# A change to a kernel

A Trainium2 kernel in Tile for eight cores. Each change is traced through the code before it is run; then its result is given, and at the end why.

## The reference

~~~python
import numpy as np
import jax
import jax.numpy as jnp
def _softmax(x, axis=-1):
    return jax.nn.softmax(x, axis=axis)
def _gelu(x):
    return jax.nn.gelu(x, approximate=True)
def _silu(x):
    return jax.nn.silu(x)
def _sigmoid(x):
    return jax.nn.sigmoid(x)
def _layernorm(x, axis=-1, eps=1e-05):
    m = jnp.mean(x, axis=axis, keepdims=True)
    v = jnp.var(x, axis=axis, keepdims=True)
    return (x - m) / jnp.sqrt(v + eps)
def _scatter_add(tgt, idx, src, axis=0):
    return tgt.at[idx].add(src)
def _segment_sum(src, seg, n):
    return jax.ops.segment_sum(src, seg, n)
kernel_name = 'mk_adj_preln_d2_adj_r2_608ef7'
def setup_float32(seed: int=0):
    np.random.seed(seed)
    _w = jnp.asarray
    def _rec_inputs():
        import jax
        import jax.numpy as jnp
        _gk = jax.random.key(0)
        x = -0.0002928 + 1 * jax.random.normal(jax.random.fold_in(_gk, 1), (4096, 256), jnp.float32)
        _a = jax.random.bernoulli(jax.random.fold_in(_gk, 2), 0.000976562, (4096, 4096))
        _a = jnp.logical_or(_a, jnp.swapaxes(_a, -1, -2))
        _a = jnp.logical_or(_a, jnp.eye(4096, dtype=bool))
        _af = _a.astype(jnp.float32)
        adj = _af
        return (x, adj)
    x, adj = _rec_inputs()
    def _L0_gnn_setup():
        import jax, jax.numpy as jnp
        import numpy as np
        N = 4096
        D = 256
        L = 2
        NEG_SLOPE = 0.01
        def _gat_layer(x, W, adj):
            proj = x @ W
            Wh, Ws = jnp.split(proj, 2, axis=-1)
            scores = Wh @ Ws.T
            a = jax.nn.softmax(scores, axis=-1) * adj
            out = a @ Wh
            out = out + x
            return jax.nn.leaky_relu(out, NEG_SLOPE)
        key = jax.random.key(0)
        k1, k2, k3 = jax.random.split(key, 3)
        inputs = jax.random.normal(k1, (N, D), dtype=jnp.float32)
        adj = jax.random.randint(k2, (N, N), 0, 2).astype(jnp.float32)
        W_stack = jax.random.normal(k3, (L, D, 2 * D), dtype=jnp.float32) * (1.0 / np.sqrt(D))
        return {'inputs': inputs, 'adj': adj, 'W_stack': W_stack}
    _L0_gnn_all = _L0_gnn_setup()
    _L0_gnn_in = {k: v for k, v in _L0_gnn_all.items() if k in ('W_stack',)}
    del _L0_gnn_all
    def _L1_gnn_setup():
        import jax, jax.numpy as jnp
        import numpy as np
        N = 4096
        IN_C = 256
        OUT_C = 256
        key = jax.random.key(0)
        k1, k2, k3 = jax.random.split(key, 3)
        adj_matrix = jax.random.uniform(k1, (N, N), dtype=jnp.float32)
        x = jax.random.uniform(k2, (N, IN_C), dtype=jnp.float32)
        weight = jax.random.uniform(k3, (IN_C, OUT_C), dtype=jnp.float32) / 4 - 0.125
        return {'x': x, 'adj_matrix': adj_matrix, 'weight': weight}
    _L1_gnn_all = _L1_gnn_setup()
    _L1_gnn_in = {k: v for k, v in _L1_gnn_all.items() if k in ('weight',)}
    del _L1_gnn_all
    return {'x': x, 'adj': adj, 'L0_gnn_W_stack': _L0_gnn_in['W_stack'], 'L1_gnn_weight': _L1_gnn_in['weight']}
def reference_float32(x, adj, L0_gnn_W_stack, L1_gnn_weight):
    import jax
    import jax.numpy as jnp
    def _L0_gnn_ref(inputs, adj, W_stack):
        import jax, jax.numpy as jnp
        import numpy as np
        N = 4096
        D = 256
        L = 2
        NEG_SLOPE = 0.01
        def _gat_layer(x, W, adj):
            proj = x @ W
            Wh, Ws = jnp.split(proj, 2, axis=-1)
            scores = Wh @ Ws.T
            a = jax.nn.softmax(scores, axis=-1) * adj
            out = a @ Wh
            out = out + x
            return jax.nn.leaky_relu(out, NEG_SLOPE)
        x = inputs
        for l in range(W_stack.shape[0]):
            x = _gat_layer(x, W_stack[l], adj)
        return x
    def _L1_gnn_ref(x, adj_matrix, weight):
        import jax, jax.numpy as jnp
        import numpy as np
        N = 4096
        IN_C = 256
        OUT_C = 256
        n = adj_matrix.shape[0]
        deg = jnp.sum(adj_matrix, axis=1)
        dinv = (deg + 1.0) ** (-0.5)
        aug = dinv[:, None] * (adj_matrix + jnp.eye(n, dtype=adj_matrix.dtype)) * dinv[None, :]
        return jax.nn.relu(aug @ x @ weight)
    h = jnp.maximum(_layernorm(x, axis=-1), 0.0)
    x = x + _L0_gnn_ref(h, adj, L0_gnn_W_stack)
    h = jnp.maximum(_layernorm(x, axis=-1), 0.0)
    x = x + _L1_gnn_ref(h, adj, L1_gnn_weight)
    return x
_drawn_inputs = setup_float32
def setup_float32(seed=0):
    import zlib
    import numpy as np
    out = dict(_drawn_inputs(seed))
    spreads = {}
    factors = {'L0_gnn_W_stack': 3.848}
    for name, (base, spread) in spreads.items():
        noise = np.random.default_rng([zlib.crc32(name.encode()), seed]).standard_normal(out[name].shape)
        drawn = base * np.exp(spread * noise) if base else spread * noise
        out[name] = jnp.asarray(drawn.astype(out[name].dtype))
    for name, factor in factors.items():
        out[name] = (out[name] * factor).astype(out[name].dtype)
    return out
def setup_inputs():
    return {k: jnp.asarray(v).astype(jnp.bfloat16) for k, v in setup_float32(0).items()}
def reference(**inputs):
    out = reference_float32(**{k: v.astype(jnp.float32) for k, v in inputs.items()})
    return jax.tree.map(lambda v: v.astype(jnp.bfloat16), out)
~~~

## The kernel

This version passes the check below.

~~~python
from contextlib import ExitStack
import concourse.bass as bass
import concourse.tile as tile
from concourse import mybir
BF = mybir.dt.bfloat16
HF = mybir.dt.float16
F32 = mybir.dt.float32
AF = mybir.ActivationFunctionType
ALU = mybir.AluOpType
AX = mybir.AxisListType
ET = mybir.EngineType
N, D, R, T = 4096, 256, 8, 4
P = 128
EPS = 1e-5
SLOPE = 0.01
def input_shard_spec():
    rows = (("core_a", "core_b", "hbm"), None)
    return {"x": rows, "adj": rows}
def kernel(tc, ins, outs):
    nc = tc.nc
    out = outs[0]
    with ExitStack() as es_:
        pool = lambda name, bufs: es_.enter_context(tc.sbuf_pool(name=name, bufs=bufs))
        pspool = lambda name, bufs: es_.enter_context(tc.psum_pool(name=name, bufs=bufs))
        const, keep, work, ework = pool("const", 1), pool("keep", 1), pool("work", 2), pool("ework", 3)
        adjp, small = pool("adjp", 3), pool("small", 3)
        ps_s, ps_t, ps_o, ps_m = pspool("ps_s", 4), pspool("ps_t", 2), pspool("ps_o", 1), pspool("ps_m", 1)
        kv = [[keep.tile([P, R, 512], HF, name=f"kv{l}_{c}") for c in range(T)] for l in range(2)]
        gg = [keep.tile([P, R, D], HF, name=f"gg{c}") for c in range(T)]
        og = [keep.tile([P, R, D], BF, name=f"og{c}") for c in range(T)]
        cc = es_.enter_context(tc.collective(
            replica_groups=[list(range(R))], shared_outs=[a[:] for a in (*kv[0], *kv[1], *gg, *og)], sems=16,
        ))
        es_.enter_context(tc.manual_schedule(engines={ET.PE, ET.DVE, ET.Activation, ET.Pool, ET.SP}))
        nc.scalar.preload_act_table_set("natural_log_exp_and_others")
        x0 = keep.tile([P, T, D], BF, name="x0")
        nc.sync.dma_start(out=x0[:], in_=ins["x"].rearrange("(t p) d -> p t d", p=P))
        wst = [const.tile([P, 2, 512], BF, name=f"wst{l}") for l in range(2)]
        wv = ins["L0_gnn_W_stack"].rearrange("l (k p) e -> l p k e", p=P)
        nc.sync.dma_start(out=wst[0][:], in_=wv[0])
        adj = [None] * T
        def load_adj(t):
            adj[t] = adjp.tile([P, N], BF, name="adj")
            nc.sync.dma_start(out=adj[t][:], in_=ins["adj"][t * P:(t + 1) * P, :])
        load_adj(0)
        zw = const.tile([P, 512], BF, name="zw")
        nc.vector.memset(zw[:], 0.0)
        ident = const.tile([P, P], BF, name="ident")
        nc.gpsimd.memset(ident[:], 0.0)
        nc.gpsimd.affine_select(
            out=ident[:], in_=ident[:], compare_op=ALU.not_equal, fill=1.0, base=0,
            pattern=[[-1, P]], channel_multiplier=1,
        )
        identh = const.tile([P, P], HF, name="identh")
        nc.vector.tensor_copy(identh[:], ident[:])
        eps_t = const.tile([P, 1], F32, name="eps_t")
        nc.vector.memset(eps_t[:], EPS)
        warm = ps_m.tile([P, 512], F32, name="misc")
        for _ in range(12):
            nc.tensor.matmul(warm[:], zw[:, 0:P], zw[:], start=True, stop=True)
        at = [[keep.tile([P, R, P], BF, name=f"at{t}_{c}") for c in range(T)] for t in range(T)]
        resid = [[keep.tile([P, D], HF, name=f"res{l}_{t}") for t in range(T)] for l in range(2)]
        xr = [keep.tile([P, D], F32, name=f"xr{t}") for t in range(T)]
        qt = [[keep.tile([P, 2, P], HF, name=f"qt{l}_{t}") for t in range(T)] for l in range(2)]
        gown = [keep.tile([P, D], HF, name=f"gown{t}") for t in range(T)]
        dinv = keep.tile([P, T], F32, name="dinv")
        ldinv = keep.tile([P, T], F32, name="ldinv")
        deg = keep.tile([P, T], F32, name="deg")
        def ln_scale(srcs, extra=None):
            n = len(srcs)
            mv = small.tile([P, n, 2], F32, name=f"ln_mv{n}")
            for i, src in enumerate(srcs):
                st = small.tile([P, 6], F32, name="ln_st")
                nc.vector.bn_stats(out=st[:], in_=src)
                nc.vector.bn_aggr(out=mv[:, i, :], in_=st[:])
            lv = small.tile([P, n], F32, name=f"ln_lv{n}")
            nc.scalar.activation(out=lv[:], in_=mv[:, :, 1], func=AF.Ln, bias=eps_t[:])
            sc = small.tile([P, n], F32, name=f"ln_sc{n}")
            nc.scalar.activation(out=sc[:], in_=lv[:], func=AF.Exp, scale=-0.5)
            if extra is not None:
                sc2 = small.tile([P, n], F32, name="ln_sc2")
                nc.vector.tensor_tensor(out=sc2[:], in0=sc[:], in1=extra, op=ALU.mult)
                sc = sc2
            nb = small.tile([P, n], F32, name=f"ln_nb{n}")
            nc.vector.scalar_tensor_tensor(out=nb[:], in0=mv[:, :, 0], scalar=-1.0, in1=sc[:], op0=ALU.mult, op1=ALU.mult)
            return sc, nb
        def bcast(dst, src, sem):
            inc = cc.remote_dma_broadcast_einops(dst[:], src[:], remote_sem=cc.sems[sem], repeat="R p f -> S p R f")
            cc.wait_inc(cc.sems[sem], inc, acquire=[dst[:]])
        def proj_a(l, t):
            tp = ps_m.tile([P, 2, P], HF, name="misc")
            for k in range(2):
                nc.tensor.transpose(tp[:, k, :], resid[l][t][:, k * P:(k + 1) * P], identh[:])
            hT = work.tile([P, 2, P], HF, name="hT")
            nc.vector.tensor_copy(hT[:], tp[:])
            return hT
        def proj_b(l, t, hT):
            pj = ps_m.tile([P, 512], F32, name="misc")
            for k in range(2):
                nc.tensor.matmul(pj[:, 0:D], hT[:, k, :], wst[l][:, k, 0:D], start=k == 0, stop=k == 1)
            for m in range(2):
                for k in range(2):
                    nc.tensor.matmul(
                        pj[:, D + m * P:D + (m + 1) * P], wst[l][:, k, D + m * P:D + (m + 1) * P], hT[:, k, :],
                        start=k == 0, stop=k == 1,
                    )
            snd = work.tile([P, 512], HF, name="snd")
            nc.scalar.activation(out=snd[:], in_=pj[:], func=AF.Copy)
            bcast(kv[l][t], snd, l * T + t)
            return snd
        def proj_c(l, t, snd):
            tq = ps_m.tile([P, 2, P], HF, name="misc")
            for k in range(2):
                nc.tensor.transpose(tq[:, k, :], snd[:, k * P:(k + 1) * P], identh[:])
            nc.vector.tensor_copy(qt[l][t][:], tq[:])
        def adj_tr(t, c):
            tp = ps_t.tile([P, R, P], BF, name="tp")
            for r in range(R):
                o = r * 512 + c * P
                nc.tensor.transpose(tp[:, r, :], adj[t][:, o:o + P], ident[:])
            nc.scalar.activation(out=at[t][c][:], in_=tp[:], func=AF.Copy)
        def ln0(ts):
            sc, nb = ln_scale([x0[:, t, :] for t in ts])
            for i, t in enumerate(ts):
                nc.scalar.activation(
                    out=resid[0][t][:], in_=x0[:, t, :], func=AF.Relu, scale=sc[:, i:i + 1], bias=nb[:, i:i + 1]
                )
        ln0([0])
        hT = proj_a(0, 0)
        ln0([1, 2, 3])
        snd = proj_b(0, 0, hT)
        for t in range(1, T):
            hT = proj_a(0, t)
            proj_c(0, t - 1, snd)
            snd = proj_b(0, t, hT)
        proj_c(0, T - 1, snd)
        load_adj(1)
        nc.sync.dma_start(out=wst[1][:], in_=wv[1])
        wg = const.tile([P, 2, D], BF, name="wg")
        nc.sync.dma_start(out=wg[:], in_=ins["L1_gnn_weight"].rearrange("(k p) e -> p k e", p=P))
        load_adj(2)
        def degree_ops(t):
            da = work.tile([P, 512], F32, name="da")
            yield lambda: nc.gpsimd.tensor_tensor(out=da[:], in0=adj[t][:, 0:512], in1=adj[t][:, 512:1024], op=ALU.add)
            for b in range(2, 8):
                yield lambda b=b: nc.gpsimd.tensor_tensor(
                    out=da[:], in0=da[:], in1=adj[t][:, b * 512:(b + 1) * 512], op=ALU.add
                )
            for w in (256, 128):
                yield lambda w=w: nc.gpsimd.tensor_tensor(out=da[:, 0:w], in0=da[:, 0:w], in1=da[:, w:2 * w], op=ALU.add)
            yield lambda: nc.vector.reduce_sum(deg[:, t:t + 1], da[:, 0:P], axis=AX.X)
        st = {}
        def s_stage(l, t, c):
            s = [ps_s.tile([P, 512], F32, name="s") for _ in range(2)]
            if (l, t) not in st:
                st[l, t] = dict(nm=small.tile([P, T], F32, name="nm"), ls=small.tile([P, 2 * T], F32, name="ls"), obs=[], n=0)
            d = st[l, t]
            i = d["n"]
            d["n"] += 1
            nm = d["nm"]
            hm = small.tile([P, 2], F32, name="hm")
            for h in range(2):
                for k in range(2):
                    nc.tensor.matmul(
                        s[h][:], qt[l][t][:, k, :],
                        kv[l][c][:, h * 4:(h + 1) * 4, D + k * P:D + (k + 1) * P], start=k == 0, stop=k == 1,
                    )
                nc.vector.reduce_max(hm[:, h:h + 1], s[h][:], axis=AX.X, negate=True)
            nc.vector.tensor_tensor(out=nm[:, i:i + 1], in0=hm[:, 0:1], in1=hm[:, 1:2], op=ALU.min)
            e = [ework.tile([P, 512], HF, name=f"e{h}") for h in range(2)]
            for h in range(2):
                nc.scalar.activation(
                    out=e[h][:], in_=s[h][:], func=AF.Exp, bias=nm[:, i:i + 1], accum_out=d["ls"][:, h * T + i:h * T + i + 1]
                )
            return e
        def t_stage(l, t, c, e):
            tp = ps_t.tile([P, R, P], HF, name="tp")
            for r in range(R):
                nc.tensor.transpose(tp[:, r, :], e[r // 4][:, (r % 4) * P:(r % 4 + 1) * P], identh[:])
            pt = ework.tile([P, R, P], HF, name="pt")
            nc.vector.tensor_tensor(out=pt[:], in0=tp[:], in1=at[t][c][:], op=ALU.mult)
            return pt
        def o_stage(l, t, c, pt):
            o = ps_o.tile([P, D], F32, name="o")
            for r in range(R):
                nc.tensor.matmul(o[:], pt[:, r, :], kv[l][c][:, r, 0:D], start=r == 0, stop=r == R - 1)
            obs = st[l, t]["obs"]
            if len(obs) < T - 1:
                ob = work.tile([P, D], F32, name=f"ob{len(obs)}")
                nc.scalar.activation(out=ob[:], in_=o[:], func=AF.Copy)
                obs.append(ob)
                return None
            return o
        def weights_a(l, t):
            d = st[l, t]
            d["nmin"] = small.tile([P, 1], F32, name="nmin")
            nc.vector.tensor_reduce(out=d["nmin"][:], in_=d["nm"][:], axis=AX.X, op=ALU.min)
            d["w"] = small.tile([P, 2, T], F32, name="w")
            for h in range(2):
                nc.scalar.activation(out=d["w"][:, h, :], in_=d["nm"][:], func=AF.Exp, scale=-1.0, bias=d["nmin"][:])
        def weights_b(l, t):
            d = st[l, t]
            junk = small.tile([P, 2 * T], F32, name="junk")
            lt = small.tile([P, 1], F32, name="lt")
            nc.vector.scalar_tensor_tensor(
                out=junk[:], in0=d["w"][:].rearrange("p h c -> p (h c)"), scalar=1.0, in1=d["ls"][:],
                op0=ALU.mult, op1=ALU.mult, accum_out=lt[:],
            )
            rl = small.tile([P, 1], F32, name="rl")
            nc.vector.reciprocal(rl[:], lt[:])
            wl = small.tile([P, T], F32, name="wl")
            nc.vector.tensor_scalar(out=wl[:], in0=d["w"][:, 0, :], scalar1=rl[:], scalar2=None, op0=ALU.mult)
            d["wl"] = wl
            d["acc"] = resid[l][t]
        def partial(l, t, i):
            d = st[l, t]
            na = work.tile([P, D], F32, name="f32w")
            nc.vector.scalar_tensor_tensor(
                out=na[:], in0=d["obs"][i][:], scalar=d["wl"][:, i:i + 1], in1=d["acc"][:], op0=ALU.mult, op1=ALU.add
            )
            d["acc"] = na
        def finish(l, t, o):
            d = st[l, t]
            pre = work.tile([P, D], F32, name="f32p")
            nc.vector.scalar_tensor_tensor(
                out=pre[:], in0=o[:], scalar=d["wl"][:, T - 1:T], in1=d["acc"][:], op0=ALU.mult, op1=ALU.add
            )
            if l == 0:
                nc.vector.scalar_tensor_tensor(out=resid[1][t][:], in0=pre[:], scalar=SLOPE, in1=pre[:], op0=ALU.mult, op1=ALU.max)
                return
            xo = work.tile([P, D], F32, name="f32p")
            nc.vector.scalar_tensor_tensor(out=xo[:], in0=pre[:], scalar=SLOPE, in1=pre[:], op0=ALU.mult, op1=ALU.max)
            nc.vector.tensor_tensor(out=xr[t][:], in0=xo[:], in1=x0[:, t, :], op=ALU.add)
            bst = small.tile([P, 6], F32, name="ln_st")
            nc.vector.bn_stats(out=bst[:], in_=xr[t][:])
            mv = small.tile([P, 2], F32, name="g_mv")
            nc.vector.bn_aggr(out=mv[:], in_=bst[:])
            lv = small.tile([P, 1], F32, name="g_lv")
            nc.scalar.activation(out=lv[:], in_=mv[:, 1:2], func=AF.Ln, bias=eps_t[:])
            sc = small.tile([P, 1], F32, name="g_sc")
            nc.scalar.activation(out=sc[:], in_=lv[:], func=AF.Exp, scale=-0.5, bias=ldinv[:, t:t + 1])
            d["g"] = (mv, sc)
        def finish_g(t):
            mv, sc = st[1, t]["g"]
            nb = small.tile([P, 1], F32, name="g_nb")
            nc.vector.scalar_tensor_tensor(out=nb[:], in0=mv[:, 0:1], scalar=-1.0, in1=sc[:], op0=ALU.mult, op1=ALU.mult)
            nc.scalar.activation(out=gown[t][:], in_=xr[t][:], func=AF.Relu, scale=sc[:], bias=nb[:])
            bcast(gg[t], gown[t], 8 + t)
        items = [(0, t, c) for t in range(T) for c in range(T)]
        items += [(1, *a) for a in ((0, 0), (0, 1), (0, 2), (1, 0), (1, 1), (0, 3), (1, 2), (1, 3))]
        items += [(1, t, c) for t in (2, 3) for c in range(T)]
        last_of = {(l, t): max(n for n, i in enumerate(items) if i[:2] == (l, t)) for l in range(2) for t in range(T)}
        zt = [None, None]
        def z_own(pr):
            z = zt[pr] = ps_s.tile([P, 2, 2, P], F32, name="s")
            for q in range(2):
                for m in range(2):
                    nc.tensor.matmul(
                        z[:, q, m, :], gown[pr * 2 + q][:, m * P:(m + 1) * P],
                        identh[:], start=q == 0 and m == 0, stop=False, skip_group_check=True,
                    )
        def z_part(t, c):
            z = zt[t // 2]
            for r in range(R):
                for m in range(2):
                    nc.tensor.matmul(
                        z[:, t % 2, m, :], gg[c][:, r, m * P:(m + 1) * P], at[t][c][:, r, :],
                        start=False, stop=False, skip_group_check=True,
                    )
        def z_fin(t):
            zb = work.tile([P, 2, P], HF, name="zb")
            nc.vector.tensor_copy(zb[:], zt[t // 2][:, t % 2])
            po = ps_m.tile([P, D], F32, name="misc")
            for k in range(2):
                nc.tensor.matmul(po[:], zb[:, k, :], wg[:, k, :], start=k == 0, stop=k == 1)
            rl = work.tile([P, D], F32, name="f32w")
            nc.scalar.activation(out=rl[:], in_=po[:], func=AF.Relu, scale=dinv[:, t:t + 1])
            fo = work.tile([P, D], BF, name="fo")
            nc.vector.tensor_tensor(out=fo[:], in0=rl[:], in1=xr[t][:], op=ALU.add)
            bcast(og[t], fo, 12 + t)
            nc.sync.dma_start(out=out.rearrange("(r t p) d -> t p r d", r=R, t=T)[t], in_=og[t][:])
        dq = [op for t in range(T) for op in degree_ops(t)]
        NI = len(items)
        es, pts = {}, {}
        pend_a, pend_b, pend_c, pend_g = [], [], [], []
        adj_tr(0, 0)
        adj_tr(0, 1)
        es[0] = s_stage(*items[0])
        for n in range(NI + 1):
            lt_prev = items[n - 1][:2] if n >= 1 and last_of[items[n - 1][:2]] == n - 1 else None
            lt_cur = items[n][:2] if n < NI and last_of[items[n][:2]] == n else None
            if n == 6:
                load_adj(3)
            if lt_cur:
                weights_a(*lt_cur)
            if n + 1 < NI:
                es[n + 1] = s_stage(*items[n + 1])
            if pend_a:
                l_, t_ = pend_a.pop(0)
                pend_b.append((l_, t_, proj_a(l_, t_)))
            elif pend_c:
                proj_c(*pend_c.pop(0))
            if pend_g:
                finish_g(pend_g.pop(0))
            if lt_cur:
                weights_b(*lt_cur)
            if n >= 1:
                if lt_prev:
                    partial(*lt_prev, 2)
                o = o_stage(*items[n - 1], pts.pop(n - 1))
                if o is not None:
                    finish(*lt_prev, o)
                    (pend_a if lt_prev[0] == 0 else pend_g).append((1, lt_prev[1]) if lt_prev[0] == 0 else lt_prev[1])
            if n < NI:
                pts[n] = t_stage(*items[n], es.pop(n))
            if lt_cur:
                partial(*lt_cur, 0)
                partial(*lt_cur, 1)
            if pend_b:
                l_, t_, hT_ = pend_b.pop(0)
                pend_c.append((l_, t_, proj_b(l_, t_, hT_)))
            if n + 2 < 16:
                adj_tr(*items[n + 2][1:])
            for _ in range(3):
                if dq and n >= 1:
                    dq.pop(0)()
            if n == 18:
                d1 = small.tile([P, T], F32, name="d1")
                nc.scalar.activation(out=d1[:], in_=deg[:], func=AF.Ln, bias=1.0)
                nc.scalar.activation(out=dinv[:], in_=d1[:], func=AF.Exp, scale=-0.5)
                nc.vector.tensor_scalar(out=ldinv[:], in0=d1[:], scalar1=-0.5, scalar2=None, op0=ALU.mult)
        finish_g(pend_g.pop(0))
        z_own(0)
        for t in range(2):
            for c in range(3):
                z_part(t, c)
        z_part(0, 3)
        z_own(1)
        z_part(1, 3)
        z_fin(0)
        z_part(2, 0)
        z_fin(1)
        for c in range(1, 4):
            z_part(2, c)
        z_part(3, 0)
        z_fin(2)
        for c in range(1, 4):
            z_part(3, c)
        z_fin(3)
~~~

## The check

Each version is built for the chip and then run in the instruction-level simulator with its race detector on. The run must end, and the outputs must be finite and agree with the reference within bounds. A version can fail by a data race, a semaphore race, a deadlock, NaN or inf, wrong values, a read of memory that it has not written, or a refusal by the build. The simulator fills memory that was never written with NaN and refuses most reads of bytes that still belong to an earlier tile. Tile gives a tile its slot at its first write; tiles of one tag take their slots in the order in which the code first writes them, while other ready work may be reordered; a deadlock over slots is found when the kernel is built. The race detector takes semaphore waits and drains, with what follows from them, as order. Queue order serves between TensorE's matmuls and transposes, except in the row-tile case below; on another engine it does not order a compute instruction's write after an earlier compute instruction's read, whatever the distance. It also counts as data races, when nothing orders them, two engines on one PSUM bank and 32-partition quadrant, reads included; two matmuls from different row tiles of one tiling mode into one bank and quadrant; and two Pool instructions in which different Q7 cores both read or both write the same 16 partitions, the cores being counted from each operand's start partition. A wait on an engine's compute instruction covers its earlier compute instructions. Most reads of SBUF or PSUM bytes last written under another tensor's name are refused, padding included.

## Change 1, to the kernel above

~~~diff
--- before.py
+++ after.py
@@ -23,8 +23,8 @@
         pool = lambda name, bufs: es_.enter_context(tc.sbuf_pool(name=name, bufs=bufs))
         pspool = lambda name, bufs: es_.enter_context(tc.psum_pool(name=name, bufs=bufs))
         const, keep, work, ework = pool("const", 1), pool("keep", 1), pool("work", 2), pool("ework", 3)
-        adjp, small = pool("adjp", 3), pool("small", 3)
-        ps_s, ps_t, ps_o, ps_m = pspool("ps_s", 4), pspool("ps_t", 2), pspool("ps_o", 1), pspool("ps_m", 1)
+        adjp, small, snd_p = pool("adjp", 3), pool("small", 3), pool("snd_p", 3)
+        ps_s, ps_t, ps_o = pspool("ps_s", 2), pspool("ps_t", 2), pspool("ps_o", 2)
         kv = [[keep.tile([P, R, 512], HF, name=f"kv{l}_{c}") for c in range(T)] for l in range(2)]
         gg = [keep.tile([P, R, D], HF, name=f"gg{c}") for c in range(T)]
         og = [keep.tile([P, R, D], BF, name=f"og{c}") for c in range(T)]
@@ -41,7 +41,7 @@
         adj = [None] * T
         def load_adj(t):
             adj[t] = adjp.tile([P, N], BF, name="adj")
-            nc.sync.dma_start(out=adj[t][:], in_=ins["adj"][t * P:(t + 1) * P, :])
+            (nc.sync if t == 0 else nc.gpsimd).dma_start(out=adj[t][:], in_=ins["adj"][t * P:(t + 1) * P, :])
         load_adj(0)
         zw = const.tile([P, 512], BF, name="zw")
         nc.vector.memset(zw[:], 0.0)
@@ -55,8 +55,8 @@
         nc.vector.tensor_copy(identh[:], ident[:])
         eps_t = const.tile([P, 1], F32, name="eps_t")
         nc.vector.memset(eps_t[:], EPS)
-        warm = ps_m.tile([P, 512], F32, name="misc")
-        for _ in range(12):
+        warm = ps_o.tile([P, 512], F32, name="o")
+        for _ in range(9):
             nc.tensor.matmul(warm[:], zw[:, 0:P], zw[:], start=True, stop=True)
         at = [[keep.tile([P, R, P], BF, name=f"at{t}_{c}") for c in range(T)] for t in range(T)]
         resid = [[keep.tile([P, D], HF, name=f"res{l}_{t}") for t in range(T)] for l in range(2)]
@@ -66,36 +66,18 @@
         dinv = keep.tile([P, T], F32, name="dinv")
         ldinv = keep.tile([P, T], F32, name="ldinv")
         deg = keep.tile([P, T], F32, name="deg")
-        def ln_scale(srcs, extra=None):
-            n = len(srcs)
-            mv = small.tile([P, n, 2], F32, name=f"ln_mv{n}")
-            for i, src in enumerate(srcs):
-                st = small.tile([P, 6], F32, name="ln_st")
-                nc.vector.bn_stats(out=st[:], in_=src)
-                nc.vector.bn_aggr(out=mv[:, i, :], in_=st[:])
-            lv = small.tile([P, n], F32, name=f"ln_lv{n}")
-            nc.scalar.activation(out=lv[:], in_=mv[:, :, 1], func=AF.Ln, bias=eps_t[:])
-            sc = small.tile([P, n], F32, name=f"ln_sc{n}")
-            nc.scalar.activation(out=sc[:], in_=lv[:], func=AF.Exp, scale=-0.5)
-            if extra is not None:
-                sc2 = small.tile([P, n], F32, name="ln_sc2")
-                nc.vector.tensor_tensor(out=sc2[:], in0=sc[:], in1=extra, op=ALU.mult)
-                sc = sc2
-            nb = small.tile([P, n], F32, name=f"ln_nb{n}")
-            nc.vector.scalar_tensor_tensor(out=nb[:], in0=mv[:, :, 0], scalar=-1.0, in1=sc[:], op0=ALU.mult, op1=ALU.mult)
-            return sc, nb
         def bcast(dst, src, sem):
             inc = cc.remote_dma_broadcast_einops(dst[:], src[:], remote_sem=cc.sems[sem], repeat="R p f -> S p R f")
             cc.wait_inc(cc.sems[sem], inc, acquire=[dst[:]])
         def proj_a(l, t):
-            tp = ps_m.tile([P, 2, P], HF, name="misc")
+            tp = ps_o.tile([P, 2, P], HF, name="o")
             for k in range(2):
                 nc.tensor.transpose(tp[:, k, :], resid[l][t][:, k * P:(k + 1) * P], identh[:])
             hT = work.tile([P, 2, P], HF, name="hT")
-            nc.vector.tensor_copy(hT[:], tp[:])
+            nc.scalar.activation(out=hT[:], in_=tp[:], func=AF.Copy)
             return hT
         def proj_b(l, t, hT):
-            pj = ps_m.tile([P, 512], F32, name="misc")
+            pj = ps_o.tile([P, 512], F32, name="o")
             for k in range(2):
                 nc.tensor.matmul(pj[:, 0:D], hT[:, k, :], wst[l][:, k, 0:D], start=k == 0, stop=k == 1)
             for m in range(2):
@@ -104,56 +86,62 @@
                         pj[:, D + m * P:D + (m + 1) * P], wst[l][:, k, D + m * P:D + (m + 1) * P], hT[:, k, :],
                         start=k == 0, stop=k == 1,
                     )
-            snd = work.tile([P, 512], HF, name="snd")
+            snd = snd_p.tile([P, 512], HF, name="snd")
             nc.scalar.activation(out=snd[:], in_=pj[:], func=AF.Copy)
             bcast(kv[l][t], snd, l * T + t)
             return snd
         def proj_c(l, t, snd):
-            tq = ps_m.tile([P, 2, P], HF, name="misc")
+            tq = ps_o.tile([P, 2, P], HF, name="o")
             for k in range(2):
                 nc.tensor.transpose(tq[:, k, :], snd[:, k * P:(k + 1) * P], identh[:])
-            nc.vector.tensor_copy(qt[l][t][:], tq[:])
+            nc.scalar.activation(out=qt[l][t][:], in_=tq[:], func=AF.Copy)
         def adj_tr(t, c):
             tp = ps_t.tile([P, R, P], BF, name="tp")
             for r in range(R):
                 o = r * 512 + c * P
                 nc.tensor.transpose(tp[:, r, :], adj[t][:, o:o + P], ident[:])
             nc.scalar.activation(out=at[t][c][:], in_=tp[:], func=AF.Copy)
-        def ln0(ts):
-            sc, nb = ln_scale([x0[:, t, :] for t in ts])
-            for i, t in enumerate(ts):
-                nc.scalar.activation(
-                    out=resid[0][t][:], in_=x0[:, t, :], func=AF.Relu, scale=sc[:, i:i + 1], bias=nb[:, i:i + 1]
-                )
-        ln0([0])
+        mv = small.tile([P, T, 2], F32, name="mv0")
+        lv = small.tile([P, T], F32, name="lv0")
+        sc = small.tile([P, T], F32, name="sc0")
+        for t in range(T):
+            bst = small.tile([P, 6], F32, name="ln_st")
+            nc.vector.bn_stats(out=bst[:], in_=x0[:, t, :])
+            nc.vector.bn_aggr(out=mv[:, t, :], in_=bst[:])
+        cent = [work.tile([P, D], F32, name="f32p" if t % 2 else "f32w") for t in range(T)]
+        for a, b in ((0, 1), (1, T)):
+            nc.scalar.activation(out=lv[:, a:b], in_=mv[:, a:b, 1], func=AF.Ln, bias=eps_t[:])
+            nc.scalar.activation(out=sc[:, a:b], in_=lv[:, a:b], func=AF.Exp, scale=-0.5)
+        for t in range(T):
+            nc.vector.tensor_scalar(
+                out=cent[t][:], in0=x0[:, t, :], scalar1=mv[:, t, 0:1], scalar2=0.0, op0=ALU.subtract, op1=ALU.max
+            )
+            nc.vector.tensor_scalar(out=resid[0][t][:], in0=cent[t][:], scalar1=sc[:, t:t + 1], scalar2=None, op0=ALU.mult)
+        snds = []
         hT = proj_a(0, 0)
-        ln0([1, 2, 3])
-        snd = proj_b(0, 0, hT)
-        for t in range(1, T):
-            hT = proj_a(0, t)
-            proj_c(0, t - 1, snd)
-            snd = proj_b(0, t, hT)
-        proj_c(0, T - 1, snd)
+        for t in range(T):
+            nxt = proj_a(0, t + 1) if t + 1 < T else None
+            snds.append(proj_b(0, t, hT))
+            hT = nxt
+        for t in range(T):
+            proj_c(0, t, snds[t])
+            adj_tr(0, t)
+        nc.gpsimd.dma_start(out=wst[1][:], in_=wv[1])
         load_adj(1)
-        nc.sync.dma_start(out=wst[1][:], in_=wv[1])
         wg = const.tile([P, 2, D], BF, name="wg")
-        nc.sync.dma_start(out=wg[:], in_=ins["L1_gnn_weight"].rearrange("(k p) e -> p k e", p=P))
+        nc.gpsimd.dma_start(out=wg[:], in_=ins["L1_gnn_weight"].rearrange("(k p) e -> p k e", p=P))
         load_adj(2)
         def degree_ops(t):
-            da = work.tile([P, 512], F32, name="da")
-            yield lambda: nc.gpsimd.tensor_tensor(out=da[:], in0=adj[t][:, 0:512], in1=adj[t][:, 512:1024], op=ALU.add)
-            for b in range(2, 8):
-                yield lambda b=b: nc.gpsimd.tensor_tensor(
-                    out=da[:], in0=da[:], in1=adj[t][:, b * 512:(b + 1) * 512], op=ALU.add
-                )
-            for w in (256, 128):
-                yield lambda w=w: nc.gpsimd.tensor_tensor(out=da[:, 0:w], in0=da[:, 0:w], in1=da[:, w:2 * w], op=ALU.add)
-            yield lambda: nc.vector.reduce_sum(deg[:, t:t + 1], da[:, 0:P], axis=AX.X)
+            da = work.tile([P, D], F32, name="da")
+            yield lambda: nc.gpsimd.tensor_tensor(out=da[:], in0=adj[t][:, 0:D], in1=adj[t][:, D:2 * D], op=ALU.add)
+            for b in range(2, N // D):
+                yield lambda b=b: nc.gpsimd.tensor_tensor(out=da[:], in0=da[:], in1=adj[t][:, b * D:(b + 1) * D], op=ALU.add)
+            yield lambda: nc.vector.reduce_sum(deg[:, t:t + 1], da[:], axis=AX.X)
         st = {}
         def s_stage(l, t, c):
-            s = [ps_s.tile([P, 512], F32, name="s") for _ in range(2)]
+            s = ps_s.tile([P, 1024], F32, name="s")
             if (l, t) not in st:
-                st[l, t] = dict(nm=small.tile([P, T], F32, name="nm"), ls=small.tile([P, 2 * T], F32, name="ls"), obs=[], n=0)
+                st[l, t] = dict(nm=small.tile([P, T], F32, name="nm"), ls=small.tile([P, T], F32, name="ls"), obs=[], n=0)
             d = st[l, t]
             i = d["n"]
             d["n"] += 1
@@ -162,21 +150,18 @@
             for h in range(2):
                 for k in range(2):
                     nc.tensor.matmul(
-                        s[h][:], qt[l][t][:, k, :],
+                        s[:, h * 512:(h + 1) * 512], qt[l][t][:, k, :],
                         kv[l][c][:, h * 4:(h + 1) * 4, D + k * P:D + (k + 1) * P], start=k == 0, stop=k == 1,
                     )
-                nc.vector.reduce_max(hm[:, h:h + 1], s[h][:], axis=AX.X, negate=True)
+                nc.vector.reduce_max(hm[:, h:h + 1], s[:, h * 512:(h + 1) * 512], axis=AX.X, negate=True)
             nc.vector.tensor_tensor(out=nm[:, i:i + 1], in0=hm[:, 0:1], in1=hm[:, 1:2], op=ALU.min)
-            e = [ework.tile([P, 512], HF, name=f"e{h}") for h in range(2)]
-            for h in range(2):
-                nc.scalar.activation(
-                    out=e[h][:], in_=s[h][:], func=AF.Exp, bias=nm[:, i:i + 1], accum_out=d["ls"][:, h * T + i:h * T + i + 1]
-                )
+            e = ework.tile([P, 1024], HF, name="e")
+            nc.scalar.activation(out=e[:], in_=s[:], func=AF.Exp, bias=nm[:, i:i + 1], accum_out=d["ls"][:, i:i + 1])
             return e
         def t_stage(l, t, c, e):
             tp = ps_t.tile([P, R, P], HF, name="tp")
             for r in range(R):
-                nc.tensor.transpose(tp[:, r, :], e[r // 4][:, (r % 4) * P:(r % 4 + 1) * P], identh[:])
+                nc.tensor.transpose(tp[:, r, :], e[:, r * P:(r + 1) * P], identh[:])
             pt = ework.tile([P, R, P], HF, name="pt")
             nc.vector.tensor_tensor(out=pt[:], in0=tp[:], in1=at[t][c][:], op=ALU.mult)
             return pt
@@ -195,30 +180,29 @@
             d = st[l, t]
             d["nmin"] = small.tile([P, 1], F32, name="nmin")
             nc.vector.tensor_reduce(out=d["nmin"][:], in_=d["nm"][:], axis=AX.X, op=ALU.min)
-            d["w"] = small.tile([P, 2, T], F32, name="w")
-            for h in range(2):
-                nc.scalar.activation(out=d["w"][:, h, :], in_=d["nm"][:], func=AF.Exp, scale=-1.0, bias=d["nmin"][:])
+            d["w"] = small.tile([P, T], F32, name="w")
+            nc.scalar.activation(out=d["w"][:], in_=d["nm"][:], func=AF.Exp, scale=-1.0, bias=d["nmin"][:])
         def weights_b(l, t):
             d = st[l, t]
-            junk = small.tile([P, 2 * T], F32, name="junk")
+            junk = small.tile([P, T], F32, name="junk")
             lt = small.tile([P, 1], F32, name="lt")
             nc.vector.scalar_tensor_tensor(
-                out=junk[:], in0=d["w"][:].rearrange("p h c -> p (h c)"), scalar=1.0, in1=d["ls"][:],
+                out=junk[:], in0=d["w"][:], scalar=1.0, in1=d["ls"][:],
                 op0=ALU.mult, op1=ALU.mult, accum_out=lt[:],
             )
             rl = small.tile([P, 1], F32, name="rl")
             nc.vector.reciprocal(rl[:], lt[:])
             wl = small.tile([P, T], F32, name="wl")
-            nc.vector.tensor_scalar(out=wl[:], in0=d["w"][:, 0, :], scalar1=rl[:], scalar2=None, op0=ALU.mult)
+            nc.vector.tensor_scalar(out=wl[:], in0=d["w"][:], scalar1=rl[:], scalar2=None, op0=ALU.mult)
             d["wl"] = wl
             d["acc"] = resid[l][t]
-        def partial(l, t, i):
-            d = st[l, t]
-            na = work.tile([P, D], F32, name="f32w")
-            nc.vector.scalar_tensor_tensor(
-                out=na[:], in0=d["obs"][i][:], scalar=d["wl"][:, i:i + 1], in1=d["acc"][:], op0=ALU.mult, op1=ALU.add
-            )
-            d["acc"] = na
+        def partial(l, t):
+            d = st[l, t]
+            for i, ob in enumerate(d["obs"]):
+                na = work.tile([P, D], F32, name="f32w")
+                nc.gpsimd.tensor_scalar(out=ob[:], in0=ob[:], scalar1=d["wl"][:, i:i + 1], scalar2=0.0, op0=ALU.mult, op1=ALU.add)
+                nc.gpsimd.tensor_tensor(out=na[:], in0=ob[:], in1=d["acc"][:], op=ALU.add)
+                d["acc"] = na
         def finish(l, t, o):
             d = st[l, t]
             pre = work.tile([P, D], F32, name="f32p")
@@ -270,7 +254,7 @@
         def z_fin(t):
             zb = work.tile([P, 2, P], HF, name="zb")
             nc.vector.tensor_copy(zb[:], zt[t // 2][:, t % 2])
-            po = ps_m.tile([P, D], F32, name="misc")
+            po = ps_o.tile([P, D], F32, name="o")
             for k in range(2):
                 nc.tensor.matmul(po[:], zb[:, k, :], wg[:, k, :], start=k == 0, stop=k == 1)
             rl = work.tile([P, D], F32, name="f32w")
@@ -283,11 +267,10 @@
         NI = len(items)
         es, pts = {}, {}
         pend_a, pend_b, pend_c, pend_g = [], [], [], []
-        adj_tr(0, 0)
-        adj_tr(0, 1)
         es[0] = s_stage(*items[0])
-        for n in range(NI + 1):
-            lt_prev = items[n - 1][:2] if n >= 1 and last_of[items[n - 1][:2]] == n - 1 else None
+        for n in range(NI + 2):
+            prev = n - 2
+            lt_prev = items[prev][:2] if prev >= 0 and last_of[items[prev][:2]] == prev else None
             lt_cur = items[n][:2] if n < NI and last_of[items[n][:2]] == n else None
             if n == 6:
                 load_adj(3)
@@ -304,24 +287,24 @@
                 finish_g(pend_g.pop(0))
             if lt_cur:
                 weights_b(*lt_cur)
-            if n >= 1:
-                if lt_prev:
-                    partial(*lt_prev, 2)
-                o = o_stage(*items[n - 1], pts.pop(n - 1))
+            if prev >= 0:
+                o = o_stage(*items[prev], pts.pop(prev))
+                if lt_cur:
+                    partial(*lt_cur)
                 if o is not None:
                     finish(*lt_prev, o)
-                    (pend_a if lt_prev[0] == 0 else pend_g).append((1, lt_prev[1]) if lt_prev[0] == 0 else lt_prev[1])
+                    if lt_prev[0] == 0:
+                        pend_a.append((1, lt_prev[1]))
+                    else:
+                        pend_g.append(lt_prev[1])
             if n < NI:
                 pts[n] = t_stage(*items[n], es.pop(n))
-            if lt_cur:
-                partial(*lt_cur, 0)
-                partial(*lt_cur, 1)
             if pend_b:
                 l_, t_, hT_ = pend_b.pop(0)
                 pend_c.append((l_, t_, proj_b(l_, t_, hT_)))
-            if n + 2 < 16:
+            if 4 <= n + 2 < 16:
                 adj_tr(*items[n + 2][1:])
-            for _ in range(3):
+            for _ in range(5):
                 if dq and n >= 1:
                     dq.pop(0)()
             if n == 18:
~~~

### Trace

1. The diff, hunk by hunk.
- Pools: `snd_p` (3 bufs) is added. PSUM pools become `ps_s` 2, `ps_t` 2, `ps_o` 2, and `ps_m` goes.
- `load_adj`, `wst[1]` and `wg` move to `nc.gpsimd` DMA, except adj 0.
- `warm`, `proj_a`, `proj_b`, `proj_c` and `po` now use tag `o`. The copies of hT and qt move to ScalarE.
- `ln_scale`/`ln0` are replaced by an inline layernorm with `cent`. The prologue order changes: four `snd` tiles are made before the first `proj_c`.
- `degree_ops` works at width 256. Five ops are popped per trip.
- `s_stage` has one [P,1024] tile, one `e` and one Exp. `ls`, `w` and `junk` shrink to [P,T].
- `partial` loops over `d["obs"]` on Pool.
- The main loop lags by two (`prev = n - 2`, `NI + 2` trips). The call `partial(*lt_prev, 2)` goes, and `partial(*lt_cur)` stands after `o_stage`.

2. PSUM space. An `s` tile is 1024 × 4 = 4096 B, two banks, and two bufs make 4. `tp` is 8 × 128 × 2 = 2048 B, and two bufs make 2. `o` is at most 2048 B, and two bufs make 2. The sum is 8 banks, exactly full. Each matmul writes `s[:, h * 512:(h + 1) * 512]`, one bank. The Exp reads both banks in one instruction after both groups end. A [P,2,2,P] `zt` tile takes 2 KiB of a slot, and the two slots serve `zt[0]` and `zt[1]`. It fits.

3. Does the prologue hang on `snd_p`? Four snds need slots and there are three, while `proj_c(0, 0, snds[0])` is written after the fourth first write. On PE the order is A0, A1, B0, A2, B1, A3, B2, B3, C0. Tag `o` alternates: warm 0, A0 1, A1 0, B0 1, A2 0, B1 1, A3 0, B2 1, B3 0, C0 1. C0 needs slot 1, which the write of snd 2 frees, and snd 2 has its own slot. PE can therefore run C0 without snd 3. C0 and the broadcast of snd 0 free the slot, and ScalarE writes snd 3. `hT` has 2 bufs: hT 2 needs B0 done, and B0 is on PE before A2. No cycle follows, provided other engines' ready work may be scheduled past the blocked write, as the check states.

4. Layernorm. Is relu kept? `(x - m)` max 0, then times a positive `sc`, equals relu of the scaled value. `cent` takes two tiles of `f32w` and two of `f32p`, 2 bufs each. `lv[:, 0:1]` and `lv[:, 1:4]` are both written before `sc` is read. All columns are written before use.

5. Degree. Each t gives 1 + 14 + 1 = 16 ops, so 64 in all, five a trip from n = 1, done at n = 13. Ops for t = 3 begin at index 48, in trip n = 10, and `load_adj(3)` is at n = 6. `deg` is read at n = 18. adj 0's slot is freed by its ops at n = 1 to 3 and by `adj_tr(0, *)` in the prologue. `at[1][0]` comes at n = 2 under `4 <= n + 2 < 16`, and `at[0][*]` in the prologue. All 16 are covered.

6. Operands. Pool's `tensor_scalar` and `tensor_tensor` in `partial` read `ob`, `wl` and `acc`, all in SBUF; the Trainium skill's page on PSUM bars GpSimd only from PSUM. The partitions match lane by lane, so no core reads another's output. ScalarE reads 2-byte PSUM transposes, which that page allows for reads.

7. Main loop, layer 0, t = 0: does every chunk reach the accumulator? Items 0 to 3 are (0,0,c). `last_of` is 3.
- n = 2: `prev` = 0, `o_stage` appends ob0. `lt_cur` is None.
- n = 3: `lt_cur` = (0,0). `weights_a` and `weights_b` set `wl` and `acc = resid`. `prev` = 1, ob1 is appended. Then `partial(*lt_cur)` enumerates `obs`, which has length 2: it adds wl[0]·ob0 and wl[1]·ob1.
- n = 4: `prev` = 2, ob2 is appended, since `len(obs)` is 2 < 3. `lt_cur` is None, so no `partial`.
- n = 5: `prev` = 3, `len(obs)` is 3, so `o` is returned. `lt_prev` = (0,0), and `finish` computes `o * wl[:, 3:4] + acc`.
The term wl[2]·ob2 is never added. The earlier call `partial(*lt_prev, 2)` did that and was removed, and `partial` has only the one call site.

8. The same count elsewhere. For (0,1): last 7, obs at n = 6 and 7, two seen, the third at n = 8 lost. (0,2) and (0,3) go likewise. Layer 1, (1,0): items 16, 17, 18 and last 21; obs come at n = 18, 19, 20, so three are seen at n = 21. That one is whole. (1,1): items 19, 20, 22 and last 23; obs come at n = 21, 22, 24, so two are seen and one is lost. (1,2): items 24 to 27, at n = 27 two seen. (1,3) the same. Seven of eight row blocks lose one of four column chunks.

9. Could the lost term be too small to matter? `wl` is the normalised weight of chunk 2 and ob2 the masked sum over 1024 columns. The scores are large with the 3.848 factor, so a row's softmax sits on few columns and the mask keeps about nine neighbours of 4096. Only rows whose heavy column is a neighbour get much from attention, and about a quarter of those sit in the lost chunk. Their values are several units, layer 1 starts from them, and the last layer spreads them to neighbours. The denominator `lt` still counts all chunks. The bounds are not printed, so this is the one room for a pass.

10. Slots for the lagged tiles. `f32w` has 2 bufs. (1,0) uses na0, na1, na2 at n = 21, with na2 live until `finish` at n = 23. `partial(1,1)` at n = 23 stands before that `finish`, and its second `na` wants na2's slot. `finish(1,0)` on VectorE needs only `o` and na2, neither from the blocked Pool op, so it runs and frees it. `pt` has 3 bufs and at most two older ones live at `t_stage`, as `o_stage` pops first. ob2 is written and never read, which leaves no read of unwritten bytes.

11. Layer 1 feed. `finish(0,3)` at n = 17, `proj_a` and `proj_b` at n = 18, `proj_c` at n = 19. `s_stage(1,0,3)`, item 21, is issued at n = 20, after kv[1][3] is broadcast. `ldinv` is set at n = 18, and the first layer-1 `finish` is at n = 23. The last `finish`, n = 33, feeds the `finish_g` after the loop. Nothing is used early.

12. Weighing. Spaces, slots, operands and order close as far as the printed lines show; the slot waits in steps 3 and 10 are the riskiest of these. The missing third partial is certain on every schedule, stays finite and reads no foreign bytes. The forecast is a run that ends with outputs off on rows that attend into the dropped chunk.

Verdict before the run: it gives wrong values (chance of passing: 7 in 100).

### Result

The version gave wrong values.

~~~text
AssertionError: relative error 2.443468e-02 > 2e-2
assert 0.02443468343626441 < 0.02
~~~

## Trying a fix

Steps 7 and 8 found it: relative error 0.02443 against the bound 0.02 follows from `wl[2]·ob2` missing in seven of eight row blocks. A repair must add whichever of `obs` remains before `finish`, without adding the first two, or (1,0)'s three, twice.

~~~diff
--- before.py
+++ after.py
@@ -197,11 +197,14 @@
             d["wl"] = wl
             d["acc"] = resid[l][t]
+            d["done"] = 0
         def partial(l, t):
             d = st[l, t]
-            for i, ob in enumerate(d["obs"]):
+            for i in range(d["done"], len(d["obs"])):
+                ob = d["obs"][i]
                 na = work.tile([P, D], F32, name="f32w")
                 nc.gpsimd.tensor_scalar(out=ob[:], in0=ob[:], scalar1=d["wl"][:, i:i + 1], scalar2=0.0, op0=ALU.mult, op1=ALU.add)
                 nc.gpsimd.tensor_tensor(out=na[:], in0=ob[:], in1=d["acc"][:], op=ALU.add)
                 d["acc"] = na
+                d["done"] = i + 1
         def finish(l, t, o):
             d = st[l, t]
@@ -289,4 +292,6 @@
                 weights_b(*lt_cur)
             if prev >= 0:
+                if lt_prev:
+                    partial(*lt_prev)
                 o = o_stage(*items[prev], pts.pop(prev))
                 if lt_cur:
~~~

The counter makes each `ob` enter `acc` once: two at `lt_cur` and the third two trips later, before `finish`; block (1,0) adds three and then none. The third `na` takes the slot of the first, whose reader is already queued, and no pool grows. `ob2` has two slots and is read one trip after its write. What remains is a smaller numerical fault hidden under an error so close to the bound; that seems unlikely. Chance of passing: 90 in 100.

The patched version passed the check.

The run confirms that the patched version meets the bound; it was not run on a chip. The patch cures the sum, since the counter `done` lets the second call add only what is left. Apart from the call for `lt_prev`, which returns in a new form, and the header of the loop in `partial`, the change stands. Except in block (1,0), Pool's last multiply and add now stand in the trip of the `finish` that needs them.

## Why change 1 failed

The rule is the code's own arithmetic: every chunk that `lt` counts must also enter the weighted sum, the first three through `acc` before `finish` and the last in `finish` itself, and a chip would compute the same wrong sum. Before the change, `partial(*lt_prev, 2)` protected these lines, as it added the last entry of `obs` just before the final chunk's `o_stage`. The patched version's pass at the same check ties the error to this term.

The trace in hindsight. Step 7 decided it, and step 8's count of seven of eight blocks recounts correctly.

One phrase is false. Step 10 says "ob2 is written and never read", but (1,0) reads it: its three obs arrive at n = 18, 19 and 20, before `partial` at n = 21, as step 8 itself has it.

Step 9 left open whether the loss exceeds the bounds, which were not printed before the run. The message settles it, by a narrow margin. The slot waits of steps 3 and 10, left as the riskiest of the rest, held at the build: the failing run reached the comparison, and the patched version passed. No second fault showed.

To carry over. When a software pipeline's lag grows by a trip and a per-index accumulation becomes a loop over a list, count by hand the list's length at every trip where the loop runs, and check that each later append still has a consumer before the final sum.
